# A change to a kernel

A Trainium2 kernel in raw Bass. Each change is traced through the code before it is run; then its result is given, and at the end why.

## The inputs

From the reference program:

~~~python
kernel_name = 'mk_vit_tower_d1_tok_img256_94b556'
~~~

The reference program's inputs, by name, type and shape:

~~~text
x: float32 [8, 3, 512, 512]
L0_tok_Wp: float32 [768, 256]
L0_tok_bp: float32 [256]
L0_tok_W1: float32 [2, 256]
L0_tok_b1: float32 [256]
L0_tok_W2: float32 [256, 256]
L0_tok_b2: float32 [256]
L0_attn_ln_gamma: float32 [256]
L0_attn_ln_beta: float32 [256]
L0_attn_W_qkv: float32 [768, 256]
L0_attn_W_gate: float32 [256, 256]
L0_attn_b_gate: float32 [256]
L0_attn_W_final: float32 [256, 256]
L0_attn_b_final: float32 [256]
L0_ffn_W1: float32 [256, 1024]
L0_ffn_b1: float32 [1024]
L0_ffn_Wg: float32 [1024, 8]
L0_ffn_bg: float32 [8]
L0_ffn_Wd: float32 [8, 1024, 256]
L0_ffn_bd: float32 [8, 256]
~~~

## The kernel

This version passes the check below. Parts that the changes do not touch are left out, as marked.

~~~python
from contextlib import ExitStack
import concourse.bass as bass
from concourse import mybir
F32 = mybir.dt.float32
F32R = mybir.dt.float32r
I32 = mybir.dt.int32
ALU = mybir.AluOpType
ACT = mybir.ActivationFunctionType
AX_X = mybir.AxisListType.X
P = 128
IMAGES = 8
TOKENS = 1024
TILES = TOKENS // P
ALL_TILES = IMAGES * TILES
D = 256
DC = D // P
KC = 3 * 16 * 16 // P
HALF = TOKENS // 2
HEADS, HD = 8, 32
GROUPS = HEADS // 4
STEPS = HEADS * TILES
HID = 1024
HC = HID // P
EXPERTS = 8
SLOTS = ALL_TILES + EXPERTS
ROW = HID + D + 4
PROB = HID + D
USED = SLOTS - 1
GUARD = 4
RING = 6
STAGED = 2
BLK = 32
CB = HALF // BLK
WD_PIECES = 2 * EXPERTS
# ... lines 35 to 38 left out
EPS = 1e-5
SCALE = float(HD) ** -0.5
def vit_layer_kernel(nc, x, w_patch, pos_in, pos_w1, pos_w2, pos_bias, ln_gamma, ln_beta, w_qk, w_v,
# ... lines 42 to 49 left out
    with ExitStack() as ctx:
        def sem(name):
            return ctx.enter_context(nc.semaphore(name))
        def tensor(stack, name, shape, dt=F32):
            return stack.enter_context(nc.sbuf_tensor(name, shape, dt))
        ps = ctx.enter_context(nc.psum_tensor("ps", [P, 8, 512], F32))
# ... lines 56 to 61 left out
        brt = tensor(ctx, "brt", [P, EXPERTS])
        sst = tensor(ctx, "sst", [P, SLOTS])
        tid = tensor(ctx, "tid", [P, ALL_TILES])
        rl = tensor(ctx, "rl", [P, TILES, EXPERTS])
        ee = tensor(ctx, "ee", [P, TILES, EXPERTS])
        pos = tensor(ctx, "pos", [P, TILES, EXPERTS])
        oh = tensor(ctx, "oh", [P, GUARD + TILES + 1, EXPERTS])
        oh_half = tensor(ctx, "oh_half", [P, 2, GUARD + TILES // 2 + 1, EXPERTS])
        run = tensor(ctx, "run", [P, 3, GUARD + TILES + 1, EXPERTS])
        red = tensor(ctx, "red", [P, 4, TILES])
        prob = tensor(ctx, "prob", [P, TILES, ROW - PROB])
        addr_f = tensor(ctx, "addr_f", [P, TILES])
# ... lines 74 to 79 stand in the diff
        wv = tensor(sa, "wv", [P, DC, D])
        hres_0 = tensor(sa, "hres_0", [P, TILES, D])
        qk = tensor(sa, "qk", [P, 2, 2, TOKENS], F32R)
        a = tensor(sa, "a", [P, TILES, D])
# ... lines 84 to 101 left out
        nt_high = tensor(rear, "nt_high", [P, DC, TOKENS], F32R)
# ... lines 103 to 114 left out
        mv = tensor(over, "mv", [P, 3, TILES, 2])
        rstd = tensor(over, "rstd", [P, 3, TILES])
        vare = tensor(over, "vare", [P, 3, TILES])
        half_neg = tensor(over, "half_neg", [P, 2, TILES])
        nmax = tensor(over, "nmax", [P, 16])
        rsum = tensor(over, "rsum", [P, 16])
        rinv = tensor(over, "rinv", [P, 2, 4])
        over.close()
        hres = (hres_0, hres_1)
# ... lines 124 to 129 stand in the diff
        sa.close()
        sc = ExitStack()
        wd_low = tensor(sc, "wd_low", [P, EXPERTS, HC, D], F32R)
        wd_high = tensor(sc, "wd_high", [P, EXPERTS, HC, D], F32R)
        hg = tensor(sc, "hg", [P, 2, 2, HC, P], F32R)
        bd = tensor(sc, "bd", [P, EXPERTS, D])
        rows = tensor(sc, "rows", [P, RING, ROW])
        tab = rows[0:SLOTS, RING - 1, 0:P]
        slot_from = tensor(sc, "slot_from", [P, SLOTS], I32)
        slot_to = tensor(sc, "slot_to", [P, SLOTS], I32)
        slot_expert = tensor(sc, "slot_expert", [P, SLOTS], I32)
        slot_f = tensor(sc, "slot_f", [P, 2, SLOTS])
# ... lines 142 to 152 stand in the diff
        for name in ("consts early setup pos_in0 pos_in1 x_first0 x_first1 x_first2 wp_in pos_mm pos_relu pos_mm2 pos_sum pos_done x_in0 x_in1 emb_mm emb_h "
                     "stats1 stats3 var1 var3 eps1 eps3 rstd1 rstd3 pow_ready "
                     "a_ready n_ready xn_ready tr_mm tr_read h_sum ha_ready qk_mm qk_hi qk_lo v_mm v_read "
                     "g_mm g_tanh stack00 stack01 stack02 stack03 stack10 stack11 stack12 stack13 score_mm max_done exp_done rinv_done vs_ready "
                     "pv_mm og_ready fin_mm fin_h h_out xt_mm xt_high xt_read ff_mm ff_act lg_mm lt_ready "
                     "lg2_mm lg_done bd_in wd_in0 wd_in1 wd_in2 wd_in3 wd_in4 wd_in5 wd_in6 wd_in7 wd_high wd_low "
                     "chain r_sub r_exp r_oh r_mm r_read prob_ready prob_out addr_ready table_in table_out row_ready tab_in tab_mm slots_ready zeroed oh_zero col_in hot_ready "
                     "wf1_high hu_done row_out0 row_out1 bias_done row_in0 row_in1 row_in2 row_in3 "
                     "row_in4 row_in5 gt_mm hg_high hg_low y_mm y_ready y_out0 y_out1 slots_in").split():
# ... lines 162 to 171 left out
        wd_in = [S[f"wd_in{i}"] for i in range(EXPERTS)]
# ... lines 173 to 181 left out
        def wait(eng, name, value):
            if not isinstance(value, int) or value > 0:
                eng.wait_ge(S[name] if isinstance(name, str) else name, value)
        def hold(eng, name, value):
            if not isinstance(value, int):
                value = eng.to_reg(value)
                eng.wait_ge(S["setup"], 1)
            wait(eng, name, value)
# ... lines 190 to 195 left out
                body(j)
        QK1_AT = {m: divmod(m, 2) for m in range(8)}
        EMBED_AT = {8 + m: divmod(m, 3) for m in range(24)}
        GATE_AT = {G_STEPS + 3 + m: divmod(m, 2) for m in range(4)}
# ... lines 200 to 206 stand in the diff
        VALUE_AT = {G_STEPS + 29: 0, G_STEPS + 31: 1}
        NORM_AT = {2 + t: t for t in range(TILES)}
        SCALE_AT = {4 * i + 4: i for i in range(15) if i != 7}
        WEIGH_AT = {k: [(i, j) for i in range(15) if i != 7 for j in range(4)
                        if k == min(4 * i + 5 + j // 2 * 2, (i // TILES + 1) * G_STEPS - 1)] for k in range(STEPS)}
        assert max(EMBED_AT) < G_STEPS and max(LOW0_AT) < STEPS
        block = ctx.enter_context(nc.Block())
        @block.sync
        def _(sp):
            for dst, src in ((posin, pos_in), (posw1, pos_w1)):
                sp.dma_start(dst, src).then_inc(S["pos_in0"], 16)
            for t in range(2):
                sp.dma_start(xt[:, t], x[0, t]).then_inc(x_in[t], 16)
            for t in range(2, TILES):
                sp.dma_start(x_first[:, t - 2], x[0, t]).then_inc(S[f"x_first{t // 2 - 1}"], 16)
            for dst, src in ((vecs[:, 0, :], ln_gamma), (vecs[:, 1, :], ln_beta), (vecs[:, 2, :], b_gate),
                             (ident[:], identity), (wqk[:], w_qk), (wv[:], w_v), (wg[:], w_gate)):
                sp.dma_start(dst, src).then_inc(S["early"], 16)
            for dst, src in ((bfin[:], b_final), (wf1_in, w_ffn1), (wfin[:], w_final), (bf1[:], b_ffn1),
                             (wr[:], w_router), (pick[:], pick_in), (up[:], upper), (rnk[:], rank), (brt[:], b_router),
                             (sst[:], slot_start), (tid[:], token_id)):
                sp.dma_start(dst, src).then_inc(S["consts"], 16)
            def load_tile(b, t):
                sp.dma_start(xt[:, t % 2], x[b, t]).then_inc(x_in[t % 2], 16)
# ... lines 231 to 250 left out
            def store_prob(b):
                wait(sp, "prob_ready", b + 1)
                sp.dma_start(rows_view[b, :, :, PROB:ROW], prob[:]).then_inc(S["prob_out"], 16)
            def load_down(m):
                if m == 0:
                    sp.wait_ge(S["emb_h"], IMAGES * TILES)
                if m == 2:
                    sp.wait_ge(S["emb_mm"], IMAGES * TILES)
                    sp.wait_ge(S["v_mm"], 4 * IMAGES)
                if m == 4:
                    sp.wait_ge(S["h_out"], 16 * (IMAGES - 1))
                    sp.wait_ge(S["xn_ready"], 2 * (IMAGES - 1))
                if m == 6:
                    for hh in range(4):
                        sp.wait_ge(stacked[1][hh], IMAGES * 3 * 16)
                if m == 10:
                    sp.wait_ge(S["h_sum"], IMAGES)
                    sp.wait_ge(S["tr_mm"], 8 * IMAGES)
                if m == 12:
                    sp.wait_ge(S["qk_mm"], 8 * IMAGES)
                if m == 13:
                    sp.wait_ge(S["g_mm"], 4 * IMAGES)
                if m == WD_PIECES - 1:
                    sp.wait_ge(S["ha_ready"], IMAGES)
                    sp.wait_ge(S["pv_mm"], 16 * IMAGES)
                piece = w_down[m].rearrange("(i n) k d -> k n i d", n=BLK)
                for k in range(P // BLK):
                    sp.dma_start(wd_piece(1, m)[k * BLK:(k + 1) * BLK].bitcast(F32), piece[k]).then_inc(wd_in[m // 2], 16)
            def image(b, par, before, after):
                load_stack(b, 0)
                if after:
                    for t in range(2):
                        hold(sp, "emb_mm", b * TILES + 7 + t)
# ... lines 284 to 286 left out
                if before:
                    for u in range(4):
                        store_hidden(b - 1, u)
                        if not after:
# ... lines 291 to 296 stand in the diff
            over_images(sp, image)
# ... lines 298 to 308 stand in the diff
        def _(pool):
            nc.gpsimd.memset(half_neg[:], -0.5).then_inc(S["pow_ready"], 1)
            pool.wait_ge(S["pow_ready"], 1)
            def root_1(b):
                hold(pool, "var1", b + 1)
                nc.gpsimd.tensor_scalar(vare[:, 0], mv[:, 0, :, 1], EPS, None, ALU.add).then_inc(S["eps1"], 1)
                nc.gpsimd.tensor_scalar(vare[:, 1], mv[:, 0, :, 1], 1.0 + EPS, EPS * EPS, ALU.mult, ALU.add
# ... lines 316 to 326 stand in the diff
                hold(pool, "a_ready", b + 1)
                nc.gpsimd.tensor_tensor(h, h, a[:], ALU.add).then_inc(S["h_sum"], 1)
                wait(pool, "h_sum", b + 1)
                nc.gpsimd.tensor_tensor(h, h, bfin[:, None, :].broadcast_to([P, TILES, D]), ALU.add
                                        ).then_inc(S["ha_ready"], 1)
            def store_rear(b, par):
                hold(pool, "fin_h", b * 4 + 4)
                nc.gpsimd.dma_start(rows_view[b, :, :, HID:PROB], hres[par][:]).then_inc(S["h_out"], 16)
            rows_zero = table.rearrange("(p q) n -> p (q n)", q=SLOTS - ALL_TILES)
            zero = gate[0:table.shape[0] // (SLOTS - ALL_TILES), 0, 0:(SLOTS - ALL_TILES) * P]
# ... lines 337 to 339 left out
            def place(b, unit, tiles):
                wait(pool, "table_in", 16)
                wait(pool, "addr_ready", unit + 1)
                for t in tiles:
                    nc.gpsimd.indirect_dma_start(
                        table_flat, bass.IndirectOffsetOnAxis(addr_i[:, t:t + 1], 0),
                        tid[:, b * TILES + t:b * TILES + t + 1], None,
                        bounds_check=EXPERTS * ALL_TILES * P - 1, oob_is_err=False).then_inc(S["table_out"], 16)
            def split_down(m):
                wait(pool, "wd_high", m + 1)
                nc.gpsimd.tensor_tensor(wd_piece(1, m), wd_piece(1, m).bitcast(F32), wd_piece(0, m).bitcast(F32), ALU.subtract
                                        ).then_inc(S["wd_low"], 1)
            pool.wait_ge(S["consts"], 16 * N_CONSTS)
# ... lines 353 to 359 stand in the diff
                    front(b + 1, 1 - par)
# ... lines 361 to 379 stand in the diff
            pool.wait_ge(S["h_out"], 16 * IMAGES)
            pool.wait_ge(S["prob_out"], 16 * IMAGES)
            def gather_rows(s):
                if s >= RING:
                    pool.wait_ge(y_out[s % 2], 16 * ((s - RING) // 2 + 1))
                nc.gpsimd.indirect_dma_start(
                    rows[:, s % RING, :], None, token_rows,
                    bass.IndirectOffsetOnAxis(slot_from[:, s:s + 1], 0)).then_inc(row_in[s % RING], 16)
            def scatter_rows(s):
                pool.wait_ge(S["y_ready"], s + 1)
                nc.gpsimd.indirect_dma_start(
                    out_rows, bass.IndirectOffsetOnAxis(slot_to[:, s:s + 1], 0), rows[:, s % RING, HID:PROB], None,
                    bounds_check=ALL_TILES * P - 1, oob_is_err=False).then_inc(y_out[s % 2], 16)
# ... lines 393 to 399 left out
        def _(pe):
            mm = nc.tensor.matmul
# ... lines 402 to 409 left out
            def first_embed(t):
# ... lines 411 to 418 left out
                last.then_inc(S["emb_mm"], 1)
# ... lines 420 to 433 left out
            def embed(b, t, part):
# ... lines 435 to 440 left out
                if part == 2:
                    last.then_inc(S["emb_mm"], 1)
# ... lines 443 to 460 left out
            def score(b, k):
# ... lines 462 to 464 left out
                if k >= SR:
                    wait(pe, "exp_done", b * STEPS + k - SR + 1)
# ... lines 467 to 498 left out
            def final(b):
                wait(pe, "og_ready", b * 4 + 4)
                for j in range(4):
                    if j >= 2:
                        wait(pe, "fin_h", b * 4 + j - 1)
                    elif b == IMAGES - 1:
# ... lines 505 to 507 left out
                        wait(pe, "v_read", b * 4 + 7 + j)
                    for t in range(2):
                        for c in range(DC):
# ... lines 511 to 518 stand in the diff
                    if j % 2 == 0:
                        wait(pe, "exp_done", exps - 1 + j // 2)
                    for t in range(4):
                        last = nc.tensor.transpose(ps[:, j, t * P:(t + 1) * P],
                                                   n[:, 4 * hf + t, c * P:(c + 1) * P], ident[:])
                    last.then_inc(S["xt_mm"], 1)
            def hidden(b, hf, k, bank):
                half = slice(hf * HALF, (hf + 1) * HALF)
                for c in range(DC):
                    w_high, w_low = wf1[:, 0, c, k * P:(k + 1) * P], wf1[:, 1, c, k * P:(k + 1) * P]
                    mm(spare(bank), w_high, nt_high[:, c, half], start=(c == 0), stop=False)
# ... lines 530 to 532 left out
            def partial_logits(b, hf, bank):
                wait(pe, "ff_act", b * 16 + 8 * hf + 8)
                for k in range(HC):
                    cg = 32 * (k % 4)
                    last = mm(spare(bank)[cg:cg + 32, :], wr[:, k, :], ht[:, k, :], start=(k < 4), stop=(k >= 4))
                last.then_inc(S["lg_mm"], 1)
            def turn_logits(b, hf, bank):
                wait(pe, "lt_ready", b * 2 + hf + 1)
                for t in range(4):
                    last = mm(spare(bank)[:, t * EXPERTS:(t + 1) * EXPERTS], lt[:, t * P:(t + 1) * P], pick[:],
                              start=True, stop=True)
                last.then_inc(S["lg2_mm"], 1)
# ... lines 545 to 555 stand in the diff
                    if k == 2:
                        wait(pe, "lg_done", b * 2 + 1)
                    else:
                        wait(pe, "ff_act", b * 16 + 8 + (k - 1 if k > 2 else 1))
                    hidden(b, 1, k, 1 if k == 1 else k)
                    if b == IMAGES - 1 and k == HALF_PREFIX:
                        prefix(b, ps[:, 0, :])
            def prefix(unit, o):
                wait(pe, "r_oh", unit + 1)
                hot, sums = (oh, run[:, 2]) if unit < IMAGES - 1 else (oh_half[:, unit % 2], run[:, 1])
                count = (TILES if unit < IMAGES - 1 else TILES // 2) + 1
                mm(o[:, 0:count * EXPERTS], up[:], hot[:, GUARD:GUARD + count].rearrange("p t e -> p (t e)"),
                   start=True, stop=False)
                mm(o[:, 0:count * EXPERTS], ones[:].bitcast(F32),
                   sums[:, GUARD:GUARD + count].rearrange("p t e -> p (t e)"), start=False, stop=True).then_inc(S["r_mm"], 1)
# ... lines 571 to 583 left out
            def image(b, par, before, after):
# ... lines 585 to 598 left out
                for k in range(STEPS):
# ... lines 600 to 625 left out
                    if k in GATE_AT:
                        hf, c = GATE_AT[k]
                        if before and hf == 0 and c == 0:
                            wait(pe, "lg_done", b * 2)
# ... lines 630 to 649 left out
                    for gi, j in WEIGH_AT[k]:
                        weigh(b, gi, j)
            over_images(pe, image)
            for j in range(4):
# ... lines 654 to 660 stand in the diff
            prefix(IMAGES, ps[:, 1, :])
# ... lines 662 to 669 stand in the diff
            def turn_rows(s):
                for c in range(2):
                    if c == 0:
                        wait(pe, row_in[s % RING], 16 * (s // RING + 1))
                    wait(pe, "hg_low", 2 * s + c - 3)
                    for q in range(4):
                        last = nc.tensor.transpose(ps[:, 2 * (s % 2) + c, q * P:(q + 1) * P],
                                                   rows[:, s % RING, (4 * c + q) * P:(4 * c + q + 1) * P], ident[:])
# ... lines 678 to 690 left out
            pe.wait_ge(S["wd_low"], WD_PIECES)
# ... lines 692 to 696 left out
        def _(act):
            actv = nc.scalar.activation
# ... lines 699 to 702 left out
            nc.scalar.dma_start(posbias, pos_bias[None, :, :].broadcast_to([P, 2, D])).then_inc(S["pos_in1"], 16)
            for j in range(4):
                act.wait_ge(S["pos_mm"], j + 1)
                actv(posr[:, j // 2, (j % 2) * HALF:(j % 2 + 1) * HALF], ps[:, 4 + j, :], ACT.Relu).then_inc(S["pos_relu"], 1)
            act.wait_ge(S["early"], 16 * N_EARLY)
            def turned(b, j):
# ... lines 709 to 713 left out
                else:
                    actv(at[:, w - 2, hf * HALF:(hf + 1) * HALF], spare(j), ACT.Identity).then_inc(S["tr_read"], 1)
# ... lines 716 to 735 left out
            def high_down(m):
                if m == 0:
                    wait(act, "score_mm", IMAGES * STEPS)
                if m == 8:
                    wait(act, "vs_ready", IMAGES * 16)
                if m == 10:
                    wait(act, "fin_mm", IMAGES * 4)
                if m == 12:
                    wait(act, "xn_ready", IMAGES * 2)
                    wait(act, "h_out", 16 * IMAGES)
                if m == 14:
# ... lines 747 to 756 stand in the diff
                        wait(act, "ff_mm", b * 16 + 8 * hf + k + 1)
                        if hf == 1:
# ... lines 759 to 766 stand in the diff
            for j in range(8):
                turned(0, j)
            for j in range(4):
# ... lines 770 to 773 left out
            actv(wf1[:, 0], wf1_in, ACT.Identity).then_inc(S["wf1_high"], 1)
            def image(b, par, before, after):
# ... lines 776 to 783 left out
                for k in range(STEPS):
                    if k == G_STEPS and before:
                        router(b - 1)
                    wait(act, "max_done", b * STEPS + k + 1)
# ... lines 788 to 816 left out
            act.wait_ge(S["wd_low"], WD_PIECES)
            for s in range(USED):
                for c in range(2):
# ... lines 820 to 822 left out
                    actv(hg[:, s % 2, 0, 4 * c:4 * c + 4, :].rearrange("p k n -> p (k n)"),
                         ps[:, 2 * (s % 2) + c, :], ACT.Identity).then_inc(S["hg_high"], 1)
        @block.vector
        def _(dve):
            V = nc.vector
            def spare(j):
                return ps[:, SPARE + j % 2, :]
            V.memset(ones[:].bitcast(F32), 1.0).then_inc(S["setup"], 1)
            dve.wait_ge(S["pos_in1"], 16 * 2)
            V.tensor_tensor(posbias[:, 0], posbias[:, 0], posbias[:, 1], ALU.add).then_inc(S["pos_sum"], 1)
            V.memset(oh[:], 0.0).then_inc(S["oh_zero"], 1)
            V.memset(oh_half[:], 0.0).then_inc(S["oh_zero"], 1)
            V.memset(run[:], 0.0).then_inc(S["oh_zero"], 1)
            dve.wait_ge(S["early"], 16 * N_EARLY)
            V.tensor_scalar(hbgate[:], bgate, 0.5, None, ALU.mult).then_inc(S["setup"], 1)
            def stats(src, b, ln):
                for t in range(TILES):
# ... lines 840 to 848 stand in the diff
                hold(dve, "rstd1", b + 1)
                for t in range(TILES):
                    last = V.tensor_scalar(dst[:, t, :], src[:, t, :], mv[:, 0, t, 0:1], rstd[:, ln - 1, t:t + 1],
                                           ALU.subtract, ALU.mult)
                last.then_inc(S[done], 1)
            def embedded(b, par, t):
                wait(dve, "emb_mm", b * TILES + (t + 1 if b else t // 2 * 2 + 2))
                if t == 0:
                    wait(dve, "h_out", b * 16 - 16)
                source = spare(t)[:, 0:D] if b else ps[:, t // 2, (t % 2) * D:(t % 2 + 1) * D]
                V.tensor_tensor(hres[par][:, t, :], source, posb[:, t, :], ALU.add).then_inc(S["emb_h"], 1)
# ... lines 860 to 862 left out
            def norm_2(b, par, before):
                if before:
                    wait(dve, "xt_mm", b * 4 - 4)
# ... lines 866 to 874 left out
            def scale_v(b, gi):
                g, i = gi // TILES, gi % TILES
                col = (4 * gi) % 16
                wait(dve, "exp_done", b * STEPS + 4 * gi + 4)
                V.reciprocal(rinv[:, gi % 2, :], rsum[:, col:col + 4]).then_inc(S["rinv_done"], 1)
                wait(dve, "rinv_done", b * 16 + gi + 1)
                wait(dve, "pv_mm", b * 16 + gi - 1)
                V.tensor_tensor(vs[:, gi % 2], v[:, i, g * P:(g + 1) * P].rearrange("p (a d) -> p a d", a=4),
                                rinv[:, gi % 2, :, None].broadcast_to([P, 4, HD]), ALU.mult).then_inc(S["vs_ready"], 1)
            def gated(b, g):
                wait(dve, "pv_mm", b * 16 + 8 * (g + 1))
                wait(dve, "g_tanh", b * 4 + 2 * (g + 1))
                for j in range(2):
                    piece = gate[:, g, j * 512:(j + 1) * 512]
                    V.scalar_tensor_tensor(piece, piece, 1.0, ps[:, O_BANK + j, :], ALU.add, ALU.mult
                                           ).then_inc(S["og_ready"], 1)
            def added(b, par):
                h = hres[par].rearrange("p t d -> p (t d)")
                wait(dve, "ha_ready", b + 1)
                for j in range(4):
                    wait(dve, "fin_mm", b * 4 + j + 1)
                    V.tensor_tensor(h[:, j * 512:(j + 1) * 512], h[:, j * 512:(j + 1) * 512], spare(j), ALU.add
# ... lines 897 to 920 stand in the diff
                                    ).then_inc(S["xt_read"], 1)
            def block_turn(b, hf, k):
                kg = k // 4
# ... lines 924 to 926 left out
                V.transpose(staged[kg][:, :, k % 4, :], ht[:, k, :].rearrange("p (j r) -> p j r", r=BLK)
# ... lines 928 to 933 left out
            def keep_logits(b, hf):
                wait(dve, "lg2_mm", b * 2 + hf + 1)
                V.tensor_tensor(rl[:, 4 * hf:4 * hf + 4, :], spare(hf)[:, 0:4 * EXPERTS].rearrange("p (t e) -> p t e", e=EXPERTS),
                                brt[:, None, :].broadcast_to([P, 4, EXPERTS]), ALU.add).then_inc(S["lg_done"], 1)
            links = [0]
            def link(ins):
                links[0] += 1
                ins.then_inc(S["chain"], 1)
            def linked():
                dve.wait_ge(S["chain"], links[0])
            def route(unit, i):
                whole = unit < IMAGES - 1
                count = TILES if whole else TILES // 2
                tiles = slice(0, TILES) if whole else slice(count * (unit - IMAGES + 1), count * (unit - IMAGES + 2))
# ... lines 948 to 951 left out
                if i == 0:
                    wait(dve, "lg_done", 2 * unit + 2 if whole else unit + IMAGES)
                    link(V.reduce_max(red[:, 0, tiles], rl[:, tiles], AX_X))
                elif i == 1:
                    linked()
                    wait(dve, "oh_zero", 3)
                    wait(dve, "r_mm", unit)
# ... lines 959 to 970 left out
                elif i in (5, 6, 7):
# ... lines 972 to 974 left out
                    ins = V.tensor_tensor(run[:, i - 5, GUARD:GUARD + count + 1, :], src[:, GUARD - first:GUARD + count + 1 - first, :],
# ... lines 976 to 980 left out
                elif i == 8:
                    wait(dve, "r_exp", unit + 1 if whole else IMAGES)
                    link(V.reduce_sum(red[:, 2, :], ee[:], AX_X))
                elif i == 9:
                    linked()
                    wait(dve, "prob_out", 16 * min(unit, IMAGES - 1))
                    V.reciprocal(prob[:], red[:, 2, :, None].broadcast_to([P, TILES, ROW - PROB])).then_inc(S["prob_ready"], 1)
                elif i == 10:
                    wait(dve, "r_mm", unit + 1)
                    linked()
                    link(V.tensor_tensor(pos[:, tiles], places[:, 0:count * EXPERTS].rearrange("p (t e) -> p t e", e=EXPERTS),
                                         base[:, unit % 2, None, :].broadcast_to(wide), ALU.add))
                    V.tensor_tensor(base[:, 1 - unit % 2, :], places[:, count * EXPERTS:(count + 1) * EXPERTS],
                                    base[:, unit % 2, :], ALU.add).then_inc(S["r_read"], 1)
                elif i == 11:
                    linked()
                    wait(dve, "r_read", unit + 1)
                    link(V.tensor_tensor(pos[:, tiles], pos[:, tiles], hot, ALU.mult))
                elif i == 12:
                    linked()
                    link(V.reduce_sum(addr_f[:, tiles], pos[:, tiles], AX_X))
                elif i == 13:
# ... lines 1003 to 1008 stand in the diff
            dve.wait_ge(S["pos_sum"], 1)
            dve.wait_ge(S["setup"], 2)
            for t in range(TILES):
                if t % 2 == 0:
                    wait(dve, "pos_mm2", t + 2)
                    V.tensor_tensor(posb[:, t:t + 2, :], ps[:, 4 + t // 2, :].rearrange("p (t d) -> p t d", t=2),
                                    posbias[:, 0, None, :].broadcast_to([P, 2, D]), ALU.add).then_inc(S["pos_done"], 1)
# ... lines 1016 to 1027 left out
            V.tensor_tensor(wf1[:, 1], wf1_in, wf1[:, 0].bitcast(F32), ALU.subtract).then_inc(S["setup"], 1)
            dve.wait_ge(S["consts"], 16 * N_CONSTS)
            V.tensor_scalar(base[:, 0, :], rnk[:], -float(ALL_TILES * P), float(EXPERTS * ALL_TILES * P), ALU.mult, ALU.add)
            V.tensor_scalar(part[:, 0:1], tid[:, 0:1], float(ALL_TILES * P), None, ALU.add)
            link(V.tensor_scalar(part[:, 1:2], tid[:, 0:1], float(ALL_TILES * P), float(P), ALU.add, ALU.mult))
            linked()
            def image(b, par, before, after):
                if before:
                    scale_v(b - 1, 15)
                    gated(b - 1, 1)
                    added(b - 1, 1 - par)
                for k in range(STEPS):
# ... lines 1040 to 1046 stand in the diff
                            for c in range(4):
                                block_turn(b - 1, 0, c)
                        if before:
                            for c in range(4, HC):
# ... lines 1051 to 1059 left out
                    wait(dve, "score_mm", b * STEPS + k + 1)
                    V.reduce_max(nmax[:, k % 16:k % 16 + 1],
                                 ps[:, 2 * (k % SR):2 * (k % SR) + 2, :].rearrange("p a n -> p (a n)"),
                                 AX_X, negate=True).then_inc(S["max_done"], 1)
# ... lines 1064 to 1069 left out
                    if before and k in ROUTE_AT:
                        for i in ROUTE_AT[k]:
                            route(b - 1, i)
                    if before and k in NORM_AT:
                        norm_3(b - 1, 1 - par, NORM_AT[k])
# ... lines 1075 to 1078 left out
                    if after and k in LOW0_AT:
                        low(b + 1, 0, LOW0_AT[k])
            over_images(dve, image)
            last_b, last_par = IMAGES - 1, (IMAGES - 1) % 2
# ... lines 1083 to 1101 stand in the diff
            link(V.tensor_scalar(cnt[:, 5, :], rnk[:], float(ALL_TILES * P), -float(EXPERTS * ALL_TILES * P), ALU.mult, ALU.add))
            linked()
            link(V.tensor_tensor(cnt[:, 1, :], final_base, cnt[:, 5, :], ALU.add))
            linked()
            link(V.tensor_scalar(cnt_i[:, 0, :], cnt[:, 1, :], float(P - 1), None, ALU.add))
            linked()
            link(V.tensor_scalar(cnt_i[:, 1, :], cnt_i[:, 0, :], 7, 7, ALU.arith_shift_right, ALU.logical_shift_left))
            linked()
            link(V.memset(cnt[:, 0, :], 1.0))
            link(V.memset(slot_f[:], 0.0))
            link(V.tensor_copy(cnt[:, 2, :], cnt_i[:, 1, :]))
            linked()
            V.tensor_tensor_scan(cnt[:, 3, :], cnt[:, 0, :], cnt[:, 2, :], 0.0, ALU.mult, ALU.add)
            link(V.tensor_scalar(cnt[:, 4, :], cnt[:, 2, :], -1.0 / P, float(ALL_TILES), ALU.mult, ALU.add))
            linked()
            link(V.scalar_tensor_tensor(cnt[:, 1, :], cnt[:, 3, :], part[:, 1:2], cnt[:, 4, :], ALU.is_le, ALU.mult))
            linked()
# ... lines 1119 to 1163 stand in the diff
                    wait(dve, "hg_high", 2 * s + c + 1)
                    V.tensor_tensor(hg[:, s % 2, 1, 4 * c:4 * c + 4, :].rearrange("p k n -> p (k n)"),
                                    ps[:, 2 * (s % 2) + c, :], high_part.bitcast(F32), ALU.subtract
                                    ).then_inc(S["hg_low"], 1)
            def expert_bias(s):
                stream = rows[:, s % RING, HID:PROB]
                e = dve.value_load(slot_expert[0:1, s:s + 1], min_val=0, max_val=EXPERTS - 1)
                wait(dve, row_in[s % RING], 16 * (s // RING + 1))
                V.scalar_tensor_tensor(stream, bd[:, bass.ds(e, 1), :].rearrange("p o d -> p (o d)"),
                                       rows[:, s % RING, PROB:PROB + 1], stream, ALU.mult, ALU.add).then_inc(S["bias_done"], 1)
            def expert_sum(s):
# ... lines 1175 to 1177 left out
                V.scalar_tensor_tensor(stream, ps[:, 4 + s % 2, 0:D], rows[:, s % RING, PROB:PROB + 1], stream,
                                       ALU.mult, ALU.add).then_inc(S["y_ready"], 1)
# ... lines 1180 to 1187 left out
def kernel(**inputs):
# ... lines 1189 to 1204 left out
    tid = (np.arange(ALL_TILES)[None, :] * P + np.arange(P)[:, None] - ALL_TILES * P).astype(f32)
    arrays = {
# ... lines 1207 to 1231 left out
        "column": c(np.tile(np.arange(P, dtype=f32), (P, 1))),
# ... lines 1233 to 1240 left out
~~~

## The check

Each version is built for the chip and then run in the instruction-level simulator with its race detector on. The run must end, and the outputs must be finite and agree with the reference within bounds. A version can fail by a data race, a semaphore race, a deadlock, NaN or inf, wrong values, a read of memory that it has not written, or a refusal by the build. The simulator fills memory that was never written with NaN and refuses most reads of bytes that still belong to an earlier tile.

## Change 1, to the kernel above

~~~diff
--- before.py
+++ after.py
@@ -74,6 +74,8 @@
         addr_i = tensor(ctx, "addr_i", [P, TILES], I32)
         base = tensor(ctx, "base", [P, 2, EXPERTS])
         part = tensor(ctx, "part", [P, 3])
+        place_i = tensor(ctx, "place_i", [P, 2, TILES], I32)
+        place_f = tensor(ctx, "place_f", [P, 2, TILES])
         sa = ExitStack()
         posb = tensor(sa, "posb", [P, TILES, D])
         wp = tensor(sa, "wp", [P, KC, D])
@@ -124,6 +126,8 @@
         stq, stk = st[:, 0], st[:, 1]
         xt_flat = xt[:].rearrange("p a k n -> p (a k n)")
         lt = xt_flat[:, 0:HALF]
+        row_hot = xt_flat[:, HALF:HALF + TILES * P].rearrange("p (t n) -> p t n", t=TILES)
+        col = row_hot[:, TILES - 1, :]
         staged = (staged_b, staged_a)
         posin = pr[0:3, 0, :]
         posw1 = pr[0:3, 1, 0:D]
@@ -142,11 +146,7 @@
         cnt_i = tensor(sc, "cnt_i", [P, 2, EXPERTS], I32)
         cnt = tensor(sc, "cnt", [P, 7, EXPERTS])
         row_i = tensor(sc, "row_i", [P, 1], I32)
-        place_i = tensor(sc, "place_i", [P, 2, TILES // 2], I32)
-        place_f = tensor(sc, "place_f", [P, 3, TILES // 2])
-        row_hot = rows[:, RING - 2, 0:TILES // 2 * P].rearrange("p (t n) -> p t n", t=TILES // 2)
-        slot_hot = rows[:, RING - 2, TILES // 2 * P:TILES // 2 * (P + SLOTS)].rearrange("p (t n) -> p t n", t=TILES // 2)
-        col = rows[:, RING - 2, HID:HID + P]
+        slot_hot = rows[:, RING - 2, 0:TILES * SLOTS].rearrange("p (t n) -> p t n", t=TILES)
         sc.close()
         wd = (wd_high, wd_low)
         S = {}
@@ -200,7 +200,7 @@
         TURN_AT = {G_STEPS + 7 + j: j for j in range(8)}
         PREFIX_AT = G_STEPS + 16
         HALF_PREFIX = 5
-        HALF_AT = {1: (0, 1), 2: (2, 3), 3: (4, 5), 4: (6,), 6: (10, 11), 7: (12, 13)}
+        HALF_AT = {1: (0, 1), 2: (2, 3), 3: (4, 5), 4: (6,), 6: (10, 11), 7: (12, 14)}
         QK0_AT = {G_STEPS + 17 + 3 * j + c: (j, c) for j in range(4) for c in range(2)}
         LOW1_AT = {k + 2: j for k, (j, c) in QK1_AT.items() if c == 1}
         LOW0_AT = {k + 2: j for k, (j, c) in QK0_AT.items() if c == 1}
@@ -291,6 +291,8 @@
                             for m in range(2 * u, 2 * u + 2):
                                 load_down(m)
                     if not after:
+                        sp.wait_ge(S["emb_mm"], IMAGES * TILES)
+                        sp.dma_start(col, column).then_inc(S["col_in"], 16)
                         for m in range(8, WD_PIECES - 1):
                             load_down(m)
                     store_prob(b - 1)
@@ -298,11 +300,9 @@
             load_down(WD_PIECES - 1)
             for u in range(4):
                 store_hidden(IMAGES - 1, u)
-            sp.wait_ge(S["lg_done"], 2 * IMAGES)
-            sp.dma_start(col, column).then_inc(S["col_in"], 16)
-            store_prob(IMAGES - 1)
             sp.wait_ge(S["ff_mm"], 16 * IMAGES)
             sp.dma_start(bd[:], b_down[None, :, :].broadcast_to([P, EXPERTS, D])).then_inc(S["bd_in"], 16)
+            store_prob(IMAGES - 1)
             for i in range(2):
                 sp.wait_ge(y_out[i], 16 * ((USED + 1 - i) // 2))
         @block.gpsimd
@@ -316,11 +316,11 @@
                                         ).then_inc(S["eps1"], 1)
                 wait(pool, "eps1", 2 * b + 2)
                 nc.gpsimd.tensor_tensor(rstd[:, 0:2], vare[:, 0:2], half_neg[:], ALU.pow).then_inc(S["rstd1"], 1)
-            def root_3(b):
-                hold(pool, "var3", b + 1)
-                nc.gpsimd.tensor_scalar(vare[:, 2], mv[:, 2, :, 1], EPS, None, ALU.add).then_inc(S["eps3"], 1)
-                wait(pool, "eps3", b + 1)
-                nc.gpsimd.tensor_tensor(rstd[:, 2], vare[:, 2], half_neg[:, 0], ALU.pow).then_inc(S["rstd3"], 1)
+            def root_3(unit, tiles):
+                hold(pool, "var3", unit + 1)
+                nc.gpsimd.tensor_scalar(vare[:, 2, tiles], mv[:, 2, tiles, 1], EPS, None, ALU.add).then_inc(S["eps3"], 1)
+                wait(pool, "eps3", unit + 1)
+                nc.gpsimd.tensor_tensor(rstd[:, 2, tiles], vare[:, 2, tiles], half_neg[:, 0, tiles], ALU.pow).then_inc(S["rstd3"], 1)
             def front(b, par):
                 root_1(b)
                 h = hres[par][:]
@@ -353,7 +353,7 @@
             front(0, 0)
             def image(b, par, before, after):
                 if before:
-                    root_3(b - 1)
+                    root_3(b - 1, slice(0, TILES))
                 if before:
                     store_rear(b - 1, 1 - par)
                 if after:
@@ -361,19 +361,19 @@
                 if before:
                     place(b - 1, b - 1, range(TILES))
             over_images(pool, image)
-            for m in range(6):
+            for m in range(4):
                 split_down(m)
-            root_3(IMAGES - 1)
+            for hf in range(2):
+                root_3(IMAGES - 1 + hf, slice(4 * hf, 4 * hf + 4))
             store_rear(IMAGES - 1, (IMAGES - 1) % 2)
             pool.wait_ge(S["xn_ready"], 2 * IMAGES)
-            for m in range(6, WD_PIECES):
+            for m in range(4, WD_PIECES):
                 split_down(m)
-            place(IMAGES - 1, IMAGES - 1, range(TILES // 2))
             pool.wait_ge(S["row_ready"], 1)
             pool.wait_ge(S["lg_done"], 2 * IMAGES)
             for i in range(STAGED):
                 pool.wait_ge(row_out[i], 16 * IMAGES * 8)
-            pool.wait_ge(S["table_out"], 16 * (ALL_TILES - TILES // 2))
+            pool.wait_ge(S["table_out"], 16 * (ALL_TILES - TILES))
             nc.gpsimd.indirect_dma_start(tab, None, table, bass.IndirectOffsetOnAxis(row_i[0:SLOTS, 0:1], 0)
                                          ).then_inc(S["tab_in"], 16)
             pool.wait_ge(S["slots_in"], 1)
@@ -511,8 +511,8 @@
                             last = mm(spare(j)[:, t * D:(t + 1) * D], gate[:, c, (2 * j + t) * P:(2 * j + t + 1) * P],
                                       wfin[:, c, :], start=(c == 0), stop=(c == DC - 1), skip_group_check=True)
                     last.then_inc(S["fin_mm"], 1)
-            def norm_turn(b, exps):
-                for j in range(4):
+            def norm_turn(b, exps, halves=(0, 1)):
+                for j in range(2 * halves[0], 2 * halves[-1] + 2):
                     hf, c = j // 2, j % 2
                     if c == 0:
                         wait(pe, "xn_ready", 2 * b + hf + 1)
@@ -545,11 +545,14 @@
             def router(b):
                 for k in range(HC):
                     if k == 0:
-                        wait(pe, "xt_read", b * 4 + 4)
+                        wait(pe, "xt_read", b * 4 + (4 if b < IMAGES - 1 else 2))
                     if k >= 2:
                         wait(pe, "ff_act", b * 16 + k - 1)
                     hidden(b, 0, k, k)
+                    if b == IMAGES - 1 and k == 2:
+                        norm_turn(b, IMAGES * STEPS, (1,))
                 partial_logits(b, 0, 0)
+                wait(pe, "xt_read", b * 4 + 4)
                 hidden(b, 1, 0, 1)
                 turn_logits(b, 0, 0)
                 for k in range(1, HC):
@@ -654,7 +657,7 @@
                 weigh(IMAGES - 1, 15, j)
             final(IMAGES - 1)
             pe.wait_ge(S["fin_h"], IMAGES * 4)
-            norm_turn(IMAGES - 1, IMAGES * STEPS)
+            norm_turn(IMAGES - 1, IMAGES * STEPS, (0,))
             router(IMAGES - 1)
             partial_logits(IMAGES - 1, 1, 0)
             turn_logits(IMAGES - 1, 1, 1)
@@ -662,8 +665,8 @@
             pe.wait_ge(S["tab_in"], 16)
             mm(ps[:, 2, 0:SLOTS], tab, ident[0:SLOTS, 0:SLOTS], start=True, stop=False)
             pe.wait_ge(S["hot_ready"], 1)
-            for t in range(TILES // 2):
-                last = mm(ps[:, 2, 0:SLOTS], row_hot[:, t, :], slot_hot[:, t, :], start=False, stop=(t == TILES // 2 - 1))
+            for t in range(TILES):
+                last = mm(ps[:, 2, 0:SLOTS], row_hot[:, t, :], slot_hot[:, t, :], start=False, stop=(t == TILES - 1))
             last.then_inc(S["tab_mm"], 1)
             pe.wait_ge(S["slots_ready"], 1)
             pe.wait_ge(S["slots_in"], 1)
@@ -747,10 +750,12 @@
                     wait(act, "xt_mm", IMAGES * 4)
                 wait(act, wd_in[m // 2], 2 * 16 * (P // BLK))
                 actv(wd_piece(0, m), wd_piece(1, m).bitcast(F32), ACT.Identity).then_inc(S["wd_high"], 1)
+            def high_norm(b, j):
+                wait(act, "xt_mm", b * 4 + j + 1)
+                actv(nt_high[:, j % 2, (j // 2) * HALF:(j // 2 + 1) * HALF], ps[:, j, :], ACT.Identity).then_inc(S["xt_high"], 1)
             def router(b):
-                for j in range(4):
-                    wait(act, "xt_mm", b * 4 + j + 1)
-                    actv(nt_high[:, j % 2, (j // 2) * HALF:(j // 2 + 1) * HALF], ps[:, j, :], ACT.Identity).then_inc(S["xt_high"], 1)
+                for j in range(4 if b < IMAGES - 1 else 2):
+                    high_norm(b, j)
                 for hf in range(2):
                     for k in range(HC):
                         bank = 1 if hf == 1 and k == 0 else k
@@ -759,8 +764,11 @@
                             wait(act, "lg_mm", b * 2 + 1)
                         wait(act, "hu_done", b * 16 + 8 * hf + k - 7)
                         actv(ht[:, k, :], spare(bank), ACT.Gelu, bias=bf1[:, k:k + 1]).then_inc(S["ff_act"], 1)
-                        if b == IMAGES - 1 and hf == 0 and k % 2 == 1:
-                            high_down(12 + k // 2)
+                        if b == IMAGES - 1 and hf == 0 and k == 2:
+                            for j in (2, 3):
+                                high_norm(b, j)
+                        if b == IMAGES - 1 and HC * hf + k in (3, 5, 7, 9):
+                            high_down(12 + (HC * hf + k - 3) // 2)
             def exponentials(r):
                 wait(act, "r_sub", r + 1)
                 actv(ee[:], ee[:], ACT.Exp).then_inc(S["r_exp"], 1)
@@ -840,9 +848,9 @@
                     last = V.bn_stats(bst[:, ln - 1, t, :], src[:, t, :])
                 last.then_inc(S[f"stats{ln}"], 1)
                 aggregate(b, ln)
-            def aggregate(b, ln):
+            def aggregate(b, ln, tiles=range(TILES)):
                 hold(dve, f"stats{ln}", b + 1)
-                for t in range(TILES):
+                for t in tiles:
                     last = V.bn_aggr(mv[:, ln - 1, t, :], bst[:, ln - 1, t, :])
                 last.then_inc(S[f"var{ln}"], 1)
             def normalise(dst, src, b, ln, done):
@@ -897,24 +905,31 @@
                                     ).then_inc(S["fin_h"], 1)
                     if j > 0:
                         stats_3(b, par, j - 1)
+                    if b == IMAGES - 1 and j == 2:
+                        aggregate(b, 3, range(TILES // 2))
                 stats_3(b, par, 3)
-                aggregate(b, 3)
+                if b < IMAGES - 1:
+                    aggregate(b, 3)
+                else:
+                    aggregate(b + 1, 3, range(TILES // 2, TILES))
             def stats_3(b, par, j):
                 wait(dve, "fin_h", b * 4 + j + 1)
                 for t in (2 * j, 2 * j + 1):
                     last = V.bn_stats(bst[:, 2, t, :], hres[par][:, t, :])
-                if j == 3:
+                if j == 3 or j == 1 and b == IMAGES - 1:
                     last.then_inc(S["stats3"], 1)
             def norm_3(b, par, t):
                 if t == 0:
                     wait(dve, "tr_mm", b * 8 + 16 if not isinstance(b, int) or b < IMAGES - 1 else b * 8 + 8)
                     hold(dve, "rstd3", b + 1)
+                elif b == IMAGES - 1 and t == TILES // 2:
+                    hold(dve, "rstd3", b + 2)
                 last = V.tensor_scalar(n[:, t, :], hres[par][:, t, :], mv[:, 2, t, 0:1], rstd[:, 2, t:t + 1],
                                        ALU.subtract, ALU.mult)
                 if t % 4 == 3:
                     last.then_inc(S["xn_ready"], 1)
-            def low_norm(b):
-                for j in range(4):
+            def low_norm(b, pieces):
+                for j in pieces:
                     piece = slice((j // 2) * HALF, (j // 2 + 1) * HALF)
                     wait(dve, "xt_high", b * 4 + j + 1)
                     V.tensor_tensor(nt_low[:, j % 2, piece], ps[:, j, :], nt_high[:, j % 2, piece].bitcast(F32), ALU.subtract
@@ -1003,6 +1018,23 @@
                     linked()
                     wait(dve, "table_out", 16 * TILES * min(unit, IMAGES - 1))
                     V.tensor_copy(addr_i[:, tiles], addr_f[:, tiles]).then_inc(S["addr_ready"], 1)
+                elif i == 14:
+                    linked()
+                    link(V.tensor_copy(place_i[:, 0, tiles], addr_f[:, tiles]))
+                    linked()
+                    link(V.tensor_scalar(place_i[:, 1, tiles], place_i[:, 0, tiles], P - 1, None, ALU.bitwise_and))
+                    linked()
+                    link(V.tensor_copy(place_f[:, 0, tiles], place_i[:, 1, tiles]))
+                    linked()
+                    link(V.tensor_tensor(place_f[:, 1, tiles], addr_f[:, tiles], place_f[:, 0, tiles], ALU.subtract))
+            def hot_rows(hf):
+                linked()
+                dve.wait_ge(S["col_in"], 16)
+                for t in range(4 * hf, 4 * hf + 4):
+                    at_tile = ALL_TILES - TILES + t
+                    last = V.tensor_scalar(row_hot[:, t, :], col, place_f[:, 0, t:t + 1], tid[:, at_tile:at_tile + 1],
+                                           ALU.is_equal, ALU.mult)
+                link(last)
             ROUTE_AT = {G_STEPS + 4: (0, 1), G_STEPS + 5: (2,), G_STEPS + 6: (3,), G_STEPS + 7: (4,), G_STEPS + 8: (5,),
                         G_STEPS + 9: (6,), G_STEPS + 10: (7,), G_STEPS + 13: (8,), G_STEPS + 14: (9,),
                         PREFIX_AT + 1: (10,), PREFIX_AT + 2: (11,), PREFIX_AT + 3: (12,), PREFIX_AT + 4: (13,)}
@@ -1040,7 +1072,7 @@
                     if k == G_STEPS:
                         scale_v(b, 7)
                         if before:
-                            low_norm(b - 1)
+                            low_norm(b - 1, range(4))
                         if after:
                             norm_1(b + 1, 1 - par)
                         if before:
@@ -1083,19 +1115,25 @@
             scale_v(last_b, 15)
             gated(last_b, 1)
             added(last_b, last_par)
-            for t in range(TILES):
-                norm_3(last_b, last_par, t)
-            low_norm(last_b)
+            for hf in range(2):
+                for t in range(4 * hf, 4 * hf + 4):
+                    norm_3(last_b, last_par, t)
+                if hf == 0:
+                    low_norm(last_b, (0, 1))
             for hf in range(2):
                 for c in range(HC):
                     block_turn(last_b, hf, c)
+                    if hf == 0 and c == 2:
+                        low_norm(last_b, (2, 3))
                     if hf == 1 and c in HALF_AT:
                         for i in HALF_AT[c]:
                             route(last_b, i)
                 logit_sums(last_b, hf)
+                if hf == 1:
+                    hot_rows(0)
                 keep_logits(last_b, hf)
             last = IMAGES - 1
-            for i in (0, 1, 2, 3, 4, 5, 6, 10):
+            for i in (0, 1, 2, 3, 4, 5, 6, 8, 9, 10):
                 route(last + 1, i)
             final_base = base[:, (IMAGES + 1) % 2, :]
             wait(dve, "r_read", IMAGES + 1)
@@ -1119,45 +1157,31 @@
             link(V.reduce_sum(part[:, 2:3], cnt[:, 1, :], AX_X))
             linked()
             V.tensor_tensor(row_i[:], part[:, 2:3], part[:, 0:1], ALU.add).then_inc(S["row_ready"], 1)
-            for i in (8, 9):
-                route(last + 1, i)
-            half = slice(TILES // 2, TILES)
             each = [P, TILES // 2, EXPERTS]
             link(V.tensor_tensor(cnt[:, 6, :], cnt[:, 3, :], cnt[:, 2, :], ALU.subtract))
-            linked()
+            for i in (11, 12, 14):
+                route(last + 1, i)
+            hot_rows(1)
             link(V.tensor_tensor(cnt[:, 6, :], cnt[:, 6, :], cnt[:, 5, :], ALU.add))
             linked()
-            link(V.tensor_tensor(pos[:, half], pos[:, half], cnt[:, 6, None, :].broadcast_to(each), ALU.add))
+            for hf in range(2):
+                link(V.tensor_tensor(pos[:, 4 * hf:4 * hf + 4], oh_half[:, (last + hf) % 2, GUARD:GUARD + TILES // 2, :],
+                                     cnt[:, 6, None, :].broadcast_to(each), ALU.mult))
             linked()
-            link(V.tensor_tensor(pos[:, half], pos[:, half], oh_half[:, IMAGES % 2, GUARD:GUARD + TILES // 2, :], ALU.mult))
+            link(V.reduce_sum(addr_f[:], pos[:], AX_X))
             linked()
-            link(V.reduce_sum(place_f[:, 0], pos[:, half], AX_X))
+            link(V.tensor_tensor(addr_f[:], addr_f[:], place_f[:, 1, :], ALU.add))
             linked()
-            link(V.tensor_copy(place_i[:, 0], place_f[:, 0]))
-            linked()
-            link(V.tensor_scalar(place_i[:, 1], place_i[:, 0], P - 1, None, ALU.bitwise_and))
-            linked()
-            link(V.tensor_copy(place_f[:, 1], place_i[:, 1]))
-            linked()
-            link(V.tensor_tensor(place_f[:, 2], place_f[:, 0], place_f[:, 1], ALU.subtract))
-            linked()
-            link(V.tensor_tensor(slot_hot, sst[:, None, :].broadcast_to([P, TILES // 2, SLOTS]),
-                                 place_f[:, 2, :, None].broadcast_to([P, TILES // 2, SLOTS]), ALU.is_equal))
-            linked()
-            link(V.tensor_tensor(slot_hot, slot_hot,
-                                 tid[:, ALL_TILES - TILES // 2:, None].broadcast_to([P, TILES // 2, SLOTS]), ALU.mult))
-            linked()
-            dve.wait_ge(S["col_in"], 16)
-            V.tensor_tensor(row_hot, col[:, None, :].broadcast_to([P, TILES // 2, P]),
-                            place_f[:, 1, :, None].broadcast_to([P, TILES // 2, P]), ALU.is_equal).then_inc(S["hot_ready"], 1)
+            V.tensor_tensor(slot_hot, sst[:, None, :].broadcast_to([P, TILES, SLOTS]),
+                            addr_f[:, :, None].broadcast_to([P, TILES, SLOTS]), ALU.is_equal).then_inc(S["hot_ready"], 1)
+            dve.wait_ge(S["tab_mm"], 1)
+            V.tensor_scalar(slot_from[:], ps[:, 2, 0:SLOTS], float(ALL_TILES * P), float(ALL_TILES * P - 1), ALU.add, ALU.min)
+            V.tensor_scalar(slot_to[:], ps[:, 2, 0:SLOTS], float(ALL_TILES * P), None, ALU.add).then_inc(S["slots_in"], 1)
             for e in range(EXPERTS):
                 link(V.scalar_tensor_tensor(slot_f[:, (e + 1) % 2, :], sst[:], cnt[:, 3, e:e + 1], slot_f[:, e % 2, :],
                                             ALU.is_ge, ALU.add))
                 linked()
             V.tensor_scalar(slot_expert[:], slot_f[:, EXPERTS % 2, :], float(EXPERTS - 1), None, ALU.min).then_inc(S["slots_ready"], 1)
-            dve.wait_ge(S["tab_mm"], 1)
-            V.tensor_scalar(slot_from[:], ps[:, 2, 0:SLOTS], float(ALL_TILES * P), float(ALL_TILES * P - 1), ALU.add, ALU.min)
-            V.tensor_scalar(slot_to[:], ps[:, 2, 0:SLOTS], float(ALL_TILES * P), None, ALU.add).then_inc(S["slots_in"], 1)
             def split_rows(s):
                 for c in range(2):
                     high_part = hg[:, s % 2, 0, 4 * c:4 * c + 4, :].rearrange("p k n -> p (k n)")
~~~

### Trace

1. Hunks in order.
 - `place_i`, `place_f` move to `ctx` as [P,2,8].
 - `row_hot` and `col` become views of `xt_flat`; `slot_hot` covers 8*72 floats of `rows[:, 4]`.
 - `HALF_AT[7]` is (12, 14).
 - sp: `col` load after `emb_mm` 64; `bd` ahead of `store_prob(7)`; its `lg_done` wait goes.
 - pool: `root_3` by halves, 4 early splits, no `place(7)`, `table_out` 896.
 - PE: `norm_turn` halves, router waits, 8 row/slot matmuls.
 - ACT: `high_norm`; `high_down` 12 to 15 move.
 - DVE: partial `aggregate`, split `norm_3`/`low_norm`, route 14, `hot_rows`, new slot arithmetic, and `slots_in` before `slots_ready`.

2. Bounds of the views. `xt[:, t]` holds one token tile; with KC = 6 and 128 columns, `xt_flat` is 2*6*128 = 1536 floats. `row_hot` is 512..1536, an exact fit, disjoint from `lt` at 0..512. `col` is 1408..1536. `slot_hot` ends at 576 of ROW = 1284. The `ctx` growth is 128 bytes, and `sc` loses more than 64 bytes. The full total cannot be formed.

3. Does the early `col` load hit live `xt`? Embedding is the printed user of the upper part, and `sp.wait_ge(S["emb_mm"], IMAGES * TILES)` requires all 64 embeddings. No later `load_tile` follows the last image. The allocation of `xt`, and so its neighbours in `sc`, is left out. `lt` in the same tensor is read by the last `turn_logits`, after most `wd` pieces are written, which fits `xt` being outside `wd`; nothing printed shows an overlap.

4. `bd` loses the `lg_done` 16 wait that came before it. What remains is `ff_mm` 128, after the `store_hidden` waits. Buffers read only by the hidden matmuls are finished then. `lg_done` 16 already implied `ff_mm` 128, so the explicit `ff_mm` wait was redundant before. Whether `bd` covers `ht`, `xt` or `lt`, which are read after the last hidden matmul, lies in left-out allocations. This remains an open risk, not a finding.

5. Statistics counts, image 7. Images 0..6 leave `stats3`, `var3`, `eps3`, `rstd3` at 7. In `added`, j = 2 first runs `stats_3(..., 1)`, which raises `stats3` to 8; `aggregate(7, 3, 0..3)` waits 8 and raises `var3` to 8. At the end `stats_3(..., 3)` gives 9 and `aggregate(8, 3, 4..7)` waits 9. Pool `root_3(7)` and `root_3(8)` wait 8 and 9 and give `rstd3` 8 and 9. `norm_3` waits 8 at t = 0 and 9 at t = 4. Each half reads only what its own count covers.

6. Could `b < IMAGES - 1` be a test on a non-integer? `route` already does `unit < IMAGES - 1` and `min(unit, IMAGES - 1)` with `unit = b - 1` inside the image loop, and `links[0]` is a Python count that only an unrolled trace keeps right. The comparisons are on ints.

7. Deadlock walk over the last router.
 - PE `norm_turn(0)` waits `xn_ready` 15, raised at t = 3.
 - ACT makes `xt_high` 29, 30; DVE `low_norm (0, 1)` gives `xt_read` 30; PE router starts on `b*4+2` = 30.
 - DVE goes on to tiles 4..7 and `xn_ready` 16.
 - PE issues hidden 0, 1, 2, then `norm_turn (1,)`: `xn_ready` 16, `exp_done` 512, banks 2 and 3.
 - ACT after Gelu k = 2 waits `xt_mm` 31, 32. Hidden 2 precedes those transposes on PE, so there is no loop.
 - DVE `block_turn` c = 2 needs that third Gelu, then `low_norm (2, 3)` needs `xt_high` 31, 32.
 - PE waits `xt_read` 32 before `hidden(b, 1, 0, 1)`, which reads half 1.
 - ACT k = 3 runs `high_down(12)`: `h_out` 128 comes from `store_rear` after both `root_3` calls. Pool's four earlier splits need only `wd_high` 4.
 Everything advances.

8. `high_down` list: HC*hf+k in (3, 5, 7, 9) gives m = 12, 13, 14, 15, each once. m = 14 waits `xt_mm` 32, already issued after hidden 2. The hardware rule on one PSUM bank and quadrant is met: banks 2 and 3 are written by PE, read by ACT after `xt_mm`, then by DVE after `xt_high`. Bank 0 is reused by `prefix` only behind `xt_read` 32.

9. Route for the halves. Unit 7 runs 0..6, 10, 11, 12, 14 on tiles 0..3. Unit 8 runs 0..6, 10, later 11, 12, 14 on tiles 4..7, and 8 and 9 on all tiles. Route 8 waits `r_exp` 8; its ACT producer needs only `r_sub`. Route 9 waits `prob_out` 112, from seven issued stores. `prob_ready` reaches 8 and sp stores it afterwards.

10. Does dropping route 13 for unit 7 starve something? `place` now runs for units 0..6, needing `addr_ready` up to 7. `table_out` is 7*8*16 = 896 = 16*(64-8). This matches pool's wait.

11. Arithmetic. Base and `cnt[:, 6]` are multiples of 128: cnt 2 is rounded by shifts of 7 and cnt 5 is a multiple of 8192. So `addr_f & 127` is the final row, and `place_f[:, 1]` plus the expert's `cnt[:, 6]` is the final slot start. The mask is `oh_half[:, (7 + hf) % 2]`: index 1 for unit 7 and 0 for unit 8, equal to `unit % 2` in `prefix`. The `reduce_sum` over `pos` overwrites `addr_f` only after route 14 and a `linked()`. `tid` moves from the slot side to the row side; the product is unchanged.

12. `hot_rows`: fp32 pointer scalars of one dtype, legal for the Vector engine. `hot_rows(0)` follows route 14 of unit 7, executed at c = 7, and starts with `linked()` plus `col_in`. Does tile 7 destroy `col` early? t runs 4, 5, 6, 7, and the last, issued after the others with no wait between them, reads `col` and overwrites it element on element. The Trainium skill warns that a same-engine read after write needs a semaphore. Each new chain (14, cnt 6, pos, `addr_f`) has `linked()` between writer and reader.

13. Does `hot_ready` also cover `row_hot`? `link(last)` was waited on by `linked()` before the final `slot_hot` instruction, so yes. PE then sums t = 0..7 into bank 2 with one start on the identity matmul.

14. Moving `slots_in` ahead: the two reads of bank 2 precede it, and PE waits on both `slots_ready` and `slots_in` before `turn_rows` writes bank 2. Gathers into `rows` follow `slots_in`, after `tab_mm` ended the reads of `tab` and `slot_hot`. `slot_expert` touches no row. The loop calling `expert_bias` is left out, but `split_rows` depends through PE on `slots_ready`.

15. Weighing. No printed line breaks. The riskiest new access is `row_hot` in `xt`, closed by `emb_mm` 64 and `col_in`; beside it stands `bd` behind `ff_mm` and the `store_hidden` waits, whose overlay is unseen. A pass is forecast; if that fails, a race or overwritten bytes at those two places is the likeliest cause.

Verdict before the run: it passes the check (chance of passing: 77 in 100).

### Result

The version failed with a semaphore race.

~~~text
SemaphoreRace: Pool (I-997) increments semaphore 158:h_out from 112 to 128 and is not ordered after SP (I-582)'s wait for it >= 112, which can be met by Pool (I-953) (incremented it to 112) and also by this update: on hardware the wait may pass after either.
~~~

## Trying a fix

SP's `load_down(4)` waits for `h_out` >= 112, meaning the stores of images 0 to 6. The message says Pool's last store, I-997 (112 to 128), is ordered neither after that wait nor after the 112 it counts. Before the change, `for m in range(6)` put `split_down(4)` first: it needs `wd_high` 5, and ACT's `high_down(4)` needs `wd_in[2]`, whose loads SP issues after the wait. With `range(4)` the last needed count is `wd_high` 4, from pieces 0 to 3, loaded before the wait. The repair can restore one order. Pool waiting for `h_out` 112 directly before its last `store_rear` does so and keeps the four early splits. The neighbouring `xn_ready` 14 wait needs nothing: DVE raises that count in its own order.

~~~diff
--- before.py
+++ after.py
@@ -366,4 +366,5 @@
             for hf in range(2):
                 root_3(IMAGES - 1 + hf, slice(4 * hf, 4 * hf + 4))
+            pool.wait_ge(S["h_out"], 16 * (IMAGES - 1))
             store_rear(IMAGES - 1, (IMAGES - 1) % 2)
             pool.wait_ge(S["xn_ready"], 2 * IMAGES)
~~~

Seven earlier stores give exactly 7*16 = 112, so the new wait is met only when all have landed, and the increment to 128 then follows every increment that SP counts. Those stores are already issued by Pool and depend on nothing later, so no deadlock arises. No memory is added. The remaining risk is a second fault hidden by the first: the earlier `bd` load or `row_hot` in `xt`, whose overlays are left out. A pass is more likely than not. Chance of passing: 80 in 100.

The patched version passed the check.

The run confirms that Pool's wait removes the race and brings no deadlock. The version was not run on a chip. The patch cures the fault and gives up only the overlap of the eighth store's issue with the seventh's landing. "Nor after the 112 it counts" goes beyond the message, which names only the wait; it follows from the rule, by which an increment races only when it is ordered after neither. The calls of `high_down` for pieces 0 to 11 are left out; that they run in the order of m is inferred from `split_down(m)`, which waits for `wd_high` m + 1.

## Why change 1 failed

For a wait for at least a count, an increment that it did not count, but by which it can also be met, must be ordered after the wait or after the increments that it counted. The Trainium skill's page on DMA gives the reason: two DMAs in flight on one semaphore can fill a count before the earlier has landed.

Before the change, the two extra splits ahead of the last store carried the first of these orders.

On a chip, 112 could therefore arrive while the seventh store still reads `hres`, which this wait appears to protect from the weight load. Harm is possible, though an image of work normally separates the stores.

The trace in hindsight. Step 7 stopped short, though its words are true: "Pool's four earlier splits need only `wd_high` 4. Everything advances." It had the decisive number but tested it only for deadlock. No step asked what order the two dropped splits had given before `store_rear`.

Reading `high_down`'s `wait(act, wd_in[m // 2], ...)` beside `load_down`'s `if m == 4` would have shown on which side of SP's wait each piece is loaded.

Step 15's "No printed line breaks" was false, since the lost order can be read from printed lines. It named the `row_hot` and `bd` overlays as the likeliest trouble; the message names neither, and the patched version passed with both unchanged. Step 10 compared `table_out` totals, but no step asked which later increments could meet a wait on `h_out`. Step 11 calls base a multiple of 128, which holds only for its first value, since route 10 adds token counts to `base`; the step's result stands, because only that first value and `cnt[:, 6]` need to be such multiples.

To carry over. When work is moved behind an instruction that increments a semaphore, check for every wait on that semaphore that does not count this increment whether the increment is still ordered after the wait or after the increments that the wait counted. A deadlock walk does not show that loss.
